# A change to a kernel

A Trainium2 kernel in raw Bass. Each change is traced through the code before it is run; then its result is given, and at the end why.

## The inputs

From the reference program:

~~~python
kernel_name = 'mk_adaln_d1_jaxref_r4_69b49a'
~~~

The reference program's inputs, by name, type and shape:

~~~text
L0_attn_out: float32 [4, 2048, 256]
L0_attn_Ww: float32 [256, 256]
L0_attn_Wr: float32 [256, 256]
L0_attn_decay: float32 [4]
L0_attn_log_alpha: float32 [4]
L0_ffn_w1_w: float32 [1024, 256]
L0_ffn_w1_s: float32 [1024]
L0_ffn_w2_w: float32 [1024, 256]
L0_ffn_w2_s: float32 [1024]
L0_ffn_h1_w: float32 [1024, 1024]
L0_ffn_h1_s: float32 [1024]
L0_ffn_h2_w: float32 [1024, 1024]
L0_ffn_h2_s: float32 [1024]
L0_ffn_w3_w: float32 [256, 1024]
L0_ffn_w3_s: float32 [256]
L0_c: float32 [4, 256]
L0_wmod: float32 [256, 1536]
~~~

## The kernel

This version passes the check below. Parts that the changes do not touch are left out, as marked.

~~~python
from contextlib import ExitStack
import numpy as np
import concourse.bass as bass
from concourse import mybir
F32 = mybir.dt.float32
F32R = mybir.dt.float32r
I32 = mybir.dt.int32
U16 = mybir.dt.uint16
ACT = mybir.ActivationFunctionType
ALU = mybir.AluOpType
AX = mybir.AxisListType
P = 128
B, T, D = 4, 2048, 256
H, DH, C = 4, 64, 64
HID = 1024
KT = D // P
HK = HID // P
NB = B // 2
NP = NB * (H // 2)
STEPS = T // C
TOK = NB * P
HB = C // 2
SB = 8
FS = SB - 1
FS_ROWS = {1: (7, 6), 2: (5, 4), 3: (3, 2, 1)}
# ... lines 26 to 31 stand in the diff
BLK_H2 = BLK_H1 + HK * HK
BLK_W3 = BLK_H2 + HK * HK
BLOCKS = BLK_W3 + HK * KT
SLOT = 8
SLOTS = BLOCKS // SLOT
UNIT_SLOTS = 2
CO_E, CO_DIST, CO_ID = 0, 1, 2
# ... lines 39 to 72 left out
def adaln_block(nc, x, wts, wv, wr, wmod, cT, scales, s3, decay, const, out):
    with ExitStack() as ctx:
        def sb(name, shape, dt=F32, c=ctx):
            return c.enter_context(nc.sbuf_tensor(name, [P] + list(shape), dt))
        def sem(name):
            return ctx.enter_context(nc.semaphore(name))
        def sems(name, n):
            return [sem(f"{name}{i}") for i in range(n)]
        main(nc, ctx, sb, sem, sems, x, wts, wv, wr, wmod, cT, scales, s3, decay, const, out)
def main(nc, ctx, sb, sem, sems, x, wts, wv, wr, wmod, cT, scales, s3, decay, const, out):
    pow_dram = nc.dram_tensor("decay_powers", (H, P), F32, kind="Internal").ap()
    duo = [ctx.enter_context(nc.psum_tensor(f"duo{i}", [P, 2, 512], F32)) for i in range(2)]
    solo = [ctx.enter_context(nc.psum_tensor(f"solo{i}", [P, 512], F32)) for i in range(2)]
    mlp = [ctx.enter_context(nc.psum_tensor(f"mlp{i}", [P, 512], F32)) for i in range(2)]
# ... lines 87 to 89 left out
    wv_sb = sb("wv_sb", [KT, D])
# ... lines 91 to 104 left out
    state = sb("state", [NP, 2, DH])
    rT = [sb(f"rT{i}", [NP, 2, C + 1]) for i in range(2)]
# ... lines 107 to 133 left out
    x_in, x_next = sem("x_in"), sem("x_next")
    decay_in, first_in, const_in, c_in, small_in = sem("decay_in"), sem("first_in"), sem("const_in"), sem("c_in"), sem("small_in")
    wmod_in, hi_in = sems("wmod_in", 2), sems("hi_in", SLOTS // UNIT_SLOTS)
    exp_ready, gamma_ready, pow_ready = sem("exp_ready"), sem("gamma_ready"), sem("pow_ready")
    pow_turned, pow_row, pow_out, pow_in, pow_full = sem("pow_turned"), sem("pow_row"), sem("pow_out"), sem("pow_in"), sem("pow_full")
    gate_done, gates_wide = sem("gate_done"), sem("gates_wide")
    rounded, checked, flag_col, flag_row, flag_set = sems("rounded", 2), sem("checked"), sem("flag_col"), sem("flag_row"), sem("flag_set")
    spread_done, mod_full, gates_spread, col_full = (sem(k) for k in (
        "spread_done", "mod_full", "gates_spread", "col_full"))
    shift_ready, gates_ready, cols_ready, near_tables, tables_ready, heads_ready, wr_ready = (sem(k) for k in (
        "shift_ready", "gates_ready", "cols_ready", "near_tables", "tables_ready", "heads_ready", "wr_ready"))
    pool_done, cleared, warm_set = sem("pool_done"), sem("cleared"), sem("warm_set")
    ident = con[:, CO_ID:CO_ID + P]
    st1 = sb("st1", [NB, 6])
    mv1 = sb("mv1", [NB, 2])
    ve1 = sb("ve1", [NB])
    rstd1 = sb("rstd1", [NB])
    h = sb("h", [NB, D])
    r = sb("r", [NB, D])
    ss = sb("ss", [NB * H])
# ... lines 154 to 166 stand in the diff
    sub_term = sb("sub_term", [2 * NP, SB])
    step_and_inv = sb("step_and_inv", [2, 2 * NP, HB])
    step_n, first_inv_t = (step_and_inv[:, i] for i in range(2))
    inv = sb("inv", [2 * NP, HB])
    diag = sb("diag", [2 * NP, C])
# ... lines 172 to 177 left out
    x1 = [sb(f"x1_{i}", [NB, D]) for i in range(2)]
# ... lines 179 to 182 left out
    xn2 = sb("xn2", [NB, D])
# ... lines 184 to 186 left out
    y = sb("y", [NB, D])
    unused = sb("unused", [1])
    w_full = sb("w_full", [SLOT, P])
    ln1_stats, ln1_mv, ln1_ve, ln1_rstd = sem("ln1_stats"), sem("ln1_mv"), sem("ln1_ve"), sem("ln1_rstd")
    h_mid, h_ready, sq_ready, ss_ready = sem("h_mid"), sem("h_ready"), sem("sq_ready"), sem("ss_ready")
    ss_floor, rinv_ready, r_ready, gah_ready, base_ready = (sem(k) for k in (
        "ss_floor", "rinv_ready", "r_ready", "gah_ready", "base_ready"))
# ... lines 194 to 199 stand in the diff
    low_ready, rows_ready, term_ready, sub_ready = sem("low_ready"), sem("rows_ready"), sem("term_ready"), sem("sub_ready")
    inv_ready, inv_t_ready, inv_moved, diag_ready = sem("inv_ready"), sem("inv_t_ready"), sem("inv_moved"), sem("diag_ready")
    step_full, step_ready, square_turned, square_ready = (sem(k) for k in (
        "step_full", "step_ready", "square_turned", "square_ready"))
    first_full, first_ready, rest_full = sem("first_full"), sem("first_ready"), sem("rest_full")
    mi_full, mi_ready, own_full, own_ready = sem("mi_full"), sem("mi_ready"), sem("own_full"), sem("own_ready")
    pred_full, inter_full, u_ready, vn_full, vn_ready, ds_full, state_ready = (sem(k) for k in (
        "pred_full", "inter_full", "u_ready", "vn_full", "vn_ready", "ds_full", "state_ready"))
    state_decayed = sem("state_decayed")
    o_state_ready, oT_ready, ao_full, ao_scaled, x1_ready = sem("o_state_ready"), sem("oT_ready"), sem("ao_full"), sem("ao_scaled"), sem("x1_ready")
    ln2_stats, ln2_mv, ln2_ve, ln2_rstd, xn2_ready = (sem(k) for k in (
        "ln2_stats", "ln2_mv", "ln2_ve", "ln2_rstd", "xn2_ready"))
    h2T_full, h2_ready, xh_ready, xl_ready = sem("h2T_full"), sem("h2_ready"), sem("xh_ready"), sem("xl_ready")
    l_full, l_act, l_ready = sems("l_full", 3), sems("l_act", 3), sems("l_ready", 3)
    prod_ready, l1_hi = sem("prod_ready"), sem("l1_hi")
    y_full, y_mid, y_ready = sems("y_full", NB), sems("y_mid", NB), sem("y_ready")
    y_out = sem("y_out")
    y_last = sems("y_last", NB)
    w_in = sem("w_in")
    y_half = sems("y_half", NB)
    layers = [(name, m, 0) for name in ("l1", "l2", "l3") for m in range(HK)]
    late = [("l3", m, 0) for m in range(HK)]
    def listed(first, columns, between):
        items = list(first)
# ... lines 224 to 246 stand in the diff
        ("intra", 0), ("fs", 0), ("fs", 1), ("fs", 2), ("fs", 3), ("expand", 0), ("far", 0), ("stats", 0, 1), ("check", 2), ("n", 1),
        ("warm", WARM_LINK), ("n", 2), ("warm", WARM_LINK), ("n", 3), ("heads", 1), ("warm", WARM_LINK), ("norm", 0, 1), ("round", 0), ("square", 0, 1), ("length", 0, 1),
        ("solve", 0), ("check", 3), ("unit", 0, 1), ("wr", 0), ("keys", 0), ("solve", 1), ("start", 0, 1), ("check", 4), ("round", 1), ("residual", 0), ("state", 0),
        ("gram", 1, 1), ("rg", 0, 1), ("intra", 0, 1), ("check", 5), ("fs", 0, 1), ("attn_out", 0), ("values", 0, 1), ("pred", 0, 1), ("warm_end", WARM_FLAG))]
    opening = [(*item, 0) for item in (
        ("norm2", 0), ("turn", 0), ("fs", 1), ("flag", 0), ("u", 0), ("flag", 1), ("ln2", 0), ("ln2", 1), ("parts", 0), ("residual", 0),
        ("round", 2), ("silu", 0))]
    second = listed([], layers[:2 * HK], {
        ("l1", 0): [("fs", 2, 0)],
        ("l1", 2): [("fs", 3, 0)],
        ("l1", 4): [("expand", 0, 0), ("far", 0, 0)],
        ("l1", 7): [("n", 1, 0), ("stats", 0, 1)],
        ("l2", 0): [("round", 3, 0), ("n", 2, 0), ("norm", 0, 1)],
# ... lines 260 to 265 left out
        ("l2", 7): [("round", 10, 0), ("values", 0, 1), ("norm2", 0, 1), ("gram", 0, 1), ("intra", 0, 1), ("residual", 0, 1)],
    })
    third = listed([], late + layers[:2 * HK], {
        ("l3", 0): [("round", 11, 0), ("fs", 0, 0)],
        ("l3", 1): [("round", 12, 0), ("pred", 0, 0), ("turn", 0, 0), ("u", 0, 0), ("fs", 1, 0)],
        ("l3", 2): [("round", 13, 0), ("fs", 2, 0)],
        ("l3", 3): [("fs", 3, 0)],
        ("l3", 4): [("ln2", 0, 0), ("expand", 0, 0), ("stats", 0, 1)],
        ("l3", 5): [("ln2", 1, 0)],
        ("l3", 6): [("n", 1, 0), ("far", 0, 0), ("norm", 0, 1), ("residual", 0, 1), ("square", 0, 1)],
        ("l3", 7): [("parts", 0, 0), ("silu", 0, 0), ("length", 0, 1), ("n", 2, 0), ("y", 0, 0), ("unit", 0, 1), ("y", 1, 0), ("n", 3, 0)],
        ("l1", 0): [("start", 0, 1)],
        ("l1", 2): [("gram", 0, 1), ("intra", 0, 1)],
# ... lines 279 to 288 stand in the diff
        return words.bitcast(U16).rearrange("p (n two) -> p two n", two=2)[:, 0, :]
    def walk(part, n, g, items):
        for name, k, ahead in items:
            a = n + ahead
            if isinstance(n, int):
                if (name, k, ahead) in late or name == "y":
                    happens = 2 <= n <= STEPS + 1
                elif name in ("l1", "l2", "norm2", "turn", "ln2", "parts", "silu"):
                    happens = 1 <= n <= STEPS
                else:
                    happens = a < STEPS
# ... lines 300 to 304 left out
    def begun(n, items):
        if items is mixed:
            return min(n + 2, STEPS) if isinstance(n, int) else n + 2
        return 3 if items is third else n + 1
# ... lines 309 to 311 left out
    def run(eng, step):
        step(1, 1, second)
        step(2, 0, third)
        passes = (STEPS - 5) // PASS
        with nc.Fori(0, passes, engines=(eng.engine,), hint_back_edge=True) as i:
            for j in range(PASS):
                step(PASS * i + 3 + j, (3 + j) % 2, mixed)
        for n in range(3 + PASS * passes, STEPS + 2):
            step(n, n % 2, mixed)
    def after(eng, semaphore, value):
        if not isinstance(value, int) or value > 0:
            eng.wait_ge(semaphore, value)
# ... lines 324 to 329 stand in the diff
        return y if second_one(a) else xin
    def h_of(a):
        return x1[1] if second_one(a) else h
    def turned_h(a):
        return mlp[0][:] if second_one(a) else duo[0][:, 0, :]
# ... lines 335 to 337 left out
        bank = mlp[e] if second_one(a) else duo[1][:, e, :]
        return bank[:, 0:NP * (C + 1)].rearrange("p (q n) -> p q n", n=C + 1)
    gated = [mlp[0], mlp[1], solo[0]]
    def nth(n, k):
        return HK * n - (HK - 1 - k)
# ... lines 343 to 350 left out
    unit = {key[:2]: u for u, key in enumerate(layers)} | {("y", b): 3 * HK + 2 * b for b in range(NB)}
    def units_done(m, u):
        return UNITS * m - (UNITS - 1 - u)
    def store_last(eng, c):
        for b in range(NB):
            eng.wait_ge(y_last[b], 1)
            eng.dma_start(tokens(out, c, STEPS - 1)[:, b:b + 1, :], y[half(c), b:b + 1, :]).then_inc(y_out, 16)
    with nc.Block() as block:
        @block.sync
        def _(sp):
# ... lines 361 to 364 left out
            def load_layers(m):
                for k in range(HK):
                    if k == 0:
                        after(sp, y_full[NB - 1], m - 1)
                    else:
                        sp.wait_ge(l_full[0], nth(m, k - 1))
                    load([(KT * i, w + KT * k, KT) for i, w in enumerate((BLK_W1, BLK_W2))])
                for k in range(HK):
                    if k == 0:
                        sp.wait_ge(l_full[0], nth(m, HK - 1))
                    else:
                        sp.wait_ge(l_full[1], nth(m, k - 1))
                    load([(0, BLK_H1 + HK * k, HK)])
            def load_late(m):
                for k in range(HK):
                    if k == 0:
                        sp.wait_ge(l_full[1], nth(m, HK - 1))
                    else:
                        sp.wait_ge(l_full[2], nth(m, k - 1))
                    load([(0, BLK_H2 + HK * k, HK)])
            def load_last(m):
                for k in range(NB):
                    if k == 0:
                        sp.wait_ge(l_full[2], nth(m, HK - 1))
# ... lines 389 to 393 left out
            def program(general):
                run(sp, lambda *args: step(general, *args))
# ... lines 396 to 401 left out
                sp.wait_ge(keys_in, 64 * (n + 1))
                for c in range(2):
                    sp.dma_start(last[C * c:C * c + 1], r[C * c + C - 1:C * c + C]).then_inc(last_in, 16)
            def move_inverse(a):
# ... lines 406 to 411 stand in the diff
            def attention(a, p):
                sp.wait_ge(base_ready, a + 1)
                if not isinstance(a, int) or a + 1 < STEPS:
                    load_tokens(a + 1)
                sp.wait_ge(r_ready, a + 1)
                keys(p)
# ... lines 418 to 429 stand in the diff
                        move_inverse(n + 1)
                    if not whole and n == STEPS + 1:
                        store_last(sp, 0)
                    else:
                        sp.wait_ge(y_ready, n - 1)
                        for c in range(2):
                            sp.dma_start(tokens(out, c, n - 2), y[half(c)]).then_inc(y_out, 16)
                if general and (whole or n <= STEPS):
# ... lines 438 to 443 stand in the diff
            sp.dma_start(con[:, CO_FIRST:CO_N], const[:, CO_FIRST:CO_N]).then_inc(const_in, 16)
            sp.wait_ge(wmod_in[1], 16)
            for i in range(SLOTS // UNIT_SLOTS):
                if i >= 2:
# ... lines 448 to 455 left out
                if i == 4:
                    sp.wait_ge(cleared, 1)
                    sp.wait_ge(r_ready, 1)
# ... lines 459 to 463 left out
            sp.wait_ge(r_ready, 2)
# ... lines 465 to 472 left out
            sp.wait_ge(y_out, 32 * (STEPS + 1))
        @block.gpsimd
        def _(pool):
            def rsqrt(dst, src, done):
                pool.tensor_tensor(dst[:], src[:], minus_half[:, 0:src.shape[1]], ALU.pow).then_inc(done, 1)
            def stats(a):
                pool.wait_ge(ln1_ve, a + 1)
                rsqrt(rstd1, ve1, ln1_rstd)
            def length(a):
# ... lines 482 to 487 left out
            def step(n, g, items):
                def part(name, k, a, p):
                    now = a + 1
                    if name == "round":
                        for u in ROUNDS_POOL.get(k, ()):
                            slot = slice(SLOT * u, SLOT * (u + 1))
                            pool.wait_ge(checked, u // UNIT_SLOTS + 1)
                            pool.tensor_copy(w_hi[:, slot, :], w_raw[:, slot, :]).then_inc(rounded[1], 1)
# ... lines 496 to 501 left out
                    if name == "residual":
                        if items is alone:
                            pool.wait_ge(gates_ready, NB)
                        if items is alone:
                            pool.wait_ge(r_ready, 2)
                        if items is opening:
                            pool.wait_ge(xl_ready, n)
                        pool.wait_ge(h_ready, now)
# ... lines 510 to 513 left out
                    if name == "rg":
                        if items is alone:
                            pool.wait_ge(heads_ready, 1)
                        pool.wait_ge(rT_ready, now)
                        pool.tensor_tensor(rg[:].rearrange("p (b q) c n -> p b (q c) n", b=NB),
                                           rT[p][:].rearrange("p (b q) c n -> p b (q c) n", b=NB)[:, :, :, 1:C + 1],
                                           head_decay[:].rearrange("p q c n -> p (q c) n").unsqueeze(1).to_broadcast([P, NB, H, C]),
                                           ALU.mult).then_inc(rg_ready, 1)
# ... lines 522 to 529 left out
                    if name == "l1":
                        pool.wait_ge(l1_hi, nth(n, k))
# ... lines 532 to 570 left out
        def _(act):
            def block_diagonal(a):
# ... lines 573 to 577 left out
                ins.then_inc(diag_ready, 1)
            def new_values(a):
                act.wait_ge(vn_full, a + 1)
                act.copy(vn[:].rearrange("p q e n -> p (q e n)"), solo[1][:]).then_inc(vn_ready, 1)
            def step(n, g, items):
                def part(name, k, a, p):
# ... lines 584 to 590 left out
                    if name == "round":
                        for u in ROUNDS_ACT.get(k, ()):
                            slot = slice(SLOT * u, SLOT * (u + 1))
                            act.wait_ge(checked, u // UNIT_SLOTS + 1)
                            act.copy(w_hi[:, slot, :], w_raw[:, slot, :]).then_inc(rounded[0], 1)
                    if name == "spread":
                        act.wait_ge(gate_done, 5)
                        act.copy(gate_cols[:].rearrange("p g k b n -> p (g k b) n"),
                                 gate_col[:].rearrange("p g k b -> p (g k b)").unsqueeze(2).to_broadcast([P, 2 * KT * B, C])).then_inc(gates_wide, 1)
                    if name == "gates":
                        for b in range(NB):
                            act.wait_ge(gates_spread, b + 1)
                            act.copy(mods[:, b, 2:4, :], mlp[b][:].rearrange("p (k d) -> p k d", k=2)).then_inc(gates_ready, 1)
                        act.wait_ge(cols_ready, 1)
# ... lines 605 to 611 stand in the diff
                    if name == "gram":
                        act.wait_ge(gram_full, now)
                        after(act, far_ready, a)
                        for e in range(2):
                            act.copy(gram[:, e], grams(a, e)[:, :, 0:C]).then_inc(gram_ready[e], 1)
                    if name == "n" and k == 3:
                        block_diagonal(a)
                    if name == "lead" or name == "solve" and k == 0:
                        act.wait_ge(own_full, now)
                        act.copy(vn[:].rearrange("p q e n -> p (q e n)"), solo[1][:]).then_inc(own_ready, 1)
                        act.wait_ge(mi_full, now)
                        act.activation(mi[:].rearrange("p k n -> p (k n)"), duo[0][:, 1, 2 * NP * HB:4 * NP * HB], ACT.Copy, scale=-1.0).then_inc(mi_ready, 1)
                    if name == "old":
                        act.wait_ge(inter_full, a)
                        act.copy(o_state[:].rearrange("p (b q) n -> p b (q n)", b=NB), duo[1][:, :, NP * DH:2 * NP * DH]).then_inc(o_state_ready, 1)
# ... lines 627 to 639 left out
                    if name == "l1":
                        act.wait_ge(l_full[0], nth(n, k))
                        if k >= 2:
                            act.wait_ge(prod_ready, nth(n, k - 2))
                        act.activation(gate[k % 2][:], gated[k % 3][:, 0:TOK], ACT.Silu,
                                       scale=scale_sb[:, 0, k:k + 1]).then_inc(l_act[0], 1)
                        for j in ([k - 1] if k > 0 else []) + ([k] if k == HK - 1 else []):
                            act.wait_ge(prod_ready, nth(n, j))
                            act.copy(act_hi[0][:, j, :], full[j % 3][:]).then_inc(l1_hi, 1)
                    if name in ("l2", "l3"):
                        layer, m = (1 if name == "l2" else 2), of_step(name, k, n)
                        act.wait_ge(l_full[layer], nth(m, k))
                        if k >= 2:
                            act.wait_ge(l_ready[layer], nth(m, k - 2))
                        else:
                            act.wait_ge(l_ready[layer - 1], nth(m, HK - 2 + k))
                        s = scale_sb[:, layer + 1, k:k + 1]
                        act.activation(full[k % 2][:], mlp[k % 2][:, 0:TOK], ACT.Gelu, scale=s)
                        act.activation(act_hi[layer % 2][:, k, :], mlp[k % 2][:, 0:TOK], ACT.Gelu, scale=s).then_inc(l_act[layer], 1)
                walk(part, n, g, items)
            act.dma_start(cT_sb[:], cT).then_inc(c_in, 16)
            act.dma_start(wmod_sb[:, :, 0:2 * D], wmod[:, :, 0:2 * D]).then_inc(wmod_in[0], 16)
# ... lines 662 to 665 left out
            act.dma_start(wmod_sb[:, :, 2 * D:6 * D], wmod[:, :, 2 * D:6 * D]).then_inc(wmod_in[1], 16)
# ... lines 667 to 672 left out
            act.activation(ca1[:, 1, :], duo[1][:, 1, D:2 * D], ACT.Identity, bias=1.0).then_inc(shift_ready, 1)
# ... lines 674 to 681 left out
        def _(dve):
# ... lines 683 to 693 left out
            def norm(name, nxt):
                a = nxt - 1
                if name == "stats":
                    if second_one(a):
                        dve.wait_ge(x_next, 32)
                    else:
                        dve.wait_ge(x_in, 32 * nxt - 32 if not isinstance(a, int) or a > 1 else 32)
                    norm_stats(x_of(a), st1, mv1, ve1, nxt, ln1_stats, ln1_mv, ln1_ve)
                if name == "norm":
# ... lines 703 to 705 left out
                    h_a, x_a = h_of(a), x_of(a)
# ... lines 707 to 712 left out
                    ins.then_inc(h_ready, 1)
                if name == "square":
                    dve.wait_ge(h_ready, nxt)
# ... lines 716 to 721 left out
                if name == "unit":
                    dve.wait_ge(rinv_ready, nxt)
                    dve.tensor_tensor(r[:].rearrange("p b (h d) -> p (b h) d", h=H), h_of(a)[:].rearrange("p b (h d) -> p (b h) d", h=H),
                                      rinv[:].unsqueeze(2).to_broadcast([P, NB * H, DH]), ALU.mult).then_inc(r_ready, 1)
# ... lines 726 to 737 left out
            def step(n, g, items):
                def low_part(layer, k):
                    dve.tensor_tensor(act_lo[layer % 2][:, k, :], full[k % 2][:], act_hi[layer % 2][:, k, :].bitcast(F32),
                                      ALU.subtract).then_inc(l_ready[layer], 1)
                def part(name, k, a, p):
# ... lines 743 to 754 left out
                            a = NPAIR + H + hp
                            ins = dve.tensor_scalar(wr_turned[:, hp, :], wr_turned[:, hp, :], gam[:, a:a + 1], None, ALU.mult)
                        ins.then_inc(wr_ready, 1)
                    if name == "start":
                        dve.wait_ge(rT_full, now)
# ... lines 760 to 765 stand in the diff
                        dve.tensor_tensor(by_head, by_head,
                                          tail_decay[:].unsqueeze(1).unsqueeze(3).to_broadcast([P, NB, H, DH]), ALU.mult).then_inc(kg_ready, 1)
                    if name == "intra":
                        if items is alone:
                            dve.wait_ge(tables_ready, 1)
                        dve.wait_ge(gram_ready[1], now)
                        for e in range(2):
                            ins = dve.tensor_tensor(intra[p][:, e], grams(a, e)[:, :, 1:C + 1], intra_mask[:, e].rearrange("p b q n -> p (b q) n"), ALU.mult)
                        ins.then_inc(intra_ready, 1)
                    if name == "u":
                        dve.wait_ge(v_ready, now)
                        dve.wait_ge(pred_full, a)
                        by_head = v[p][:].rearrange("p b (q e d) -> p e (b q) d", e=2, d=DH)
                        dve.tensor_tensor(by_head, by_head, duo[0][:, :, 0:NP * DH].rearrange("p e (q d) -> p e q d", q=NP), ALU.subtract).then_inc(u_ready, 1)
                    if name == "fs" and k == 0:
                        dve.wait_ge(near_ready, now)
                        dve.tensor_reduce(low[:], near[:].rearrange("p e q (a n) -> p (e q) n a", n=SB), AX.X, ALU.add).then_inc(low_ready, 1)
                        dve.tensor_copy(sub[:], con[:, CO_EYE:CO_EYE + SB].unsqueeze(1).to_broadcast([P, 2 * NP, SB])).then_inc(sub_ready, 1)
                    if name == "fs" and k > 0:
                        rows, at = {}, 0
# ... lines 786 to 816 left out
                    if name == "state":
# ... lines 818 to 822 left out
                        if items is alone:
                            dve.tensor_copy(o, outputs).then_inc(oT_ready, 1)
                            dve.tensor_copy(s, change).then_inc(state_ready, 1)
                        else:
# ... lines 827 to 829 left out
                            dve.tensor_tensor(s, s, change, ALU.add).then_inc(state_ready, 1)
                    if name == "attn_out":
# ... lines 832 to 834 left out
                        dve.tensor_tensor(xo[:], duo[1][:, 0, :].rearrange("p (b n) -> p b n", b=NB),
                                          ga, ALU.mult).then_inc(ao_scaled, 1)
                        dve.wait_ge(ao_scaled, now)
# ... lines 838 to 852 left out
                    if name == "l1":
                        dve.wait_ge(l_act[0], nth(n, k))
                        if k >= 3:
                            dve.wait_ge(l_ready[0], nth(n, k - 3))
                        up, s = gated[k % 3][:, TOK:2 * TOK], scale_sb[:, 1, k:k + 1]
                        dve.scalar_tensor_tensor(full[k % 3][:], up, s, gate[k % 2][:], ALU.mult, ALU.mult).then_inc(prod_ready, 1)
                    if name in ("l2", "l3"):
                        layer, m = (1 if name == "l2" else 2), of_step(name, k, n)
                        dve.wait_ge(l_act[layer], nth(m, k))
                        low_part(layer, k)
                    if name == "y":
# ... lines 864 to 867 left out
                        dve.tensor_tensor(y[:, k, :], mlp[k][:, 0:D], gbs[:, k, :], ALU.mult).then_inc(y_mid[k], 1)
# ... lines 869 to 930 left out
            dve.tensor_copy(pow_row_sb[0:H, :], solo[1][0:H, 0:P]).then_inc(pow_row, 1)
# ... lines 932 to 934 left out
            dve.tensor_scalar(ca1[:, 0, :], duo[1][:, 0, D:2 * D], 1.0, None, ALU.add).then_inc(shift_ready, 1)
# ... lines 936 to 945 left out
        def _(pe):
# ... lines 947 to 961 left out
            def old_state(b, hp, c, e):
                q, col = b * (H // 2) + hp, NP * DH + (2 * hp + c) * C
                return pe.matmul(duo[1][half(1 - e), b, col:col + C], state[half(e), q, c, :], rg[half(e), q, c, :], start=True, stop=True)
            def corner(m, e, q, c):
                return pe.matmul(solo[1][quarter(c, 1), q * P + DH * e:q * P + DH * e + DH], mi[quarter(c, 0), m, :],
# ... lines 967 to 970 left out
            def step(general, n, g, items):
                def weights_in(m, u):
                    pe.wait_ge(w_in, 32 * units_done(m, u))
                def product(dst, w, parts, is_first, is_last):
                    for i, part in enumerate(parts):
# ... lines 976 to 982 stand in the diff
                        if k == 2:
                            pe.wait_ge(v_ready, begun(n, items))
                        if k == 0:
                            if items is second:
                                pe.wait_ge(rounded[1], 4)
# ... lines 988 to 992 left out
                        if k >= 3:
                            pe.wait_ge(prod_ready, nth(n, k - 3))
                        if general:
                            weights_in(n, unit[name, k])
                        for i, w in enumerate((BLK_W1, BLK_W2)):
                            for j in range(KT):
                                mm = product(bank[:, i * TOK:(i + 1) * TOK], (w_hi[:, w + KT * k + j, :], w_full[:, KT * i + j, :]),
                                             (xh[:, j, :], xl[:, j, :]), j == 0, j == KT - 1)
                        mm.then_inc(l_full[0], 1)
                    if name in ("l2", "l3"):
# ... lines 1003 to 1028 stand in the diff
                    rows = slice(k * P, (k + 1) * P)
                    if k == 0 and js[0] == 0:
                        pe.wait_ge(l_act[2], nth(m, HK - 2))
                        if items is third:
                            pe.wait_ge(rounded[1], 9)
                    if k == 1 and js[0] == 0:
                        pe.wait_ge(l_act[2], nth(m, HK - 1))
                    for j in js:
                        if first_time:
                            pe.wait_ge(l_ready[2], nth(m, j))
                        u, first = unit["y", k] + j // (HK // 2), KT * (j % (HK // 2))
                        if general and first == 0:
                            weights_in(m, u)
                        w3 = w_hi[:, BLK_W3 + KT * j:BLK_W3 + KT * (j + 1), :].rearrange("p a n -> p (a n)")
                        w3_full = w_full[:, first:first + KT, :].rearrange("p a n -> p (a n)")
                        for i, part in enumerate((hi, lo)):
                            ops = (part[:, j, rows].bitcast(F32), w3_full) if general else (part[:, j, rows], w3)
                            mm = pe.matmul(mlp[k][:, 0:D], *ops, start=j == 0 and i == 0, stop=j == HK - 1 and i == 1)
                        if general and j == HK // 2 - 1:
                            mm.then_inc(y_half[k], 1)
                    if js[-1] == HK - 1:
# ... lines 1050 to 1057 stand in the diff
                        last_layer(0, True, range(HK - 1))
                    if name == "y" and k == 1 and not general:
                        last_layer(1, False, range(HK // 2))
                        last_layer(0, True, range(HK - 1, HK))
                        last_layer(1, False, range(HK // 2, HK))
                    if name == "gates":
                        pe.wait_ge(cols_ready, 1)
                        pe.wait_ge(gates_wide, 1)
                        for b in range(NB):
                            for i in range(2 * KT):
                                mm = pe.transpose(mlp[b][:, i * P:(i + 1) * P], gate_cols[:, i // KT, i % KT, 2 * b:2 * b + 2, :].rearrange("p b n -> p (b n)"), ident)
                            mm.then_inc(gates_spread, 1)
# ... lines 1070 to 1073 left out
                    if name == "flag" and k == 0:
                        pe.wait_ge(flag_col, 1)
                        pe.transpose(duo[1][0:1, 1, 0:P], any_low[:], ident).then_inc(flag_row, 1)
                    if name == "ready":
                        pe.wait_ge(small_in, 5 * 16)
                    if name == "tables":
# ... lines 1080 to 1082 left out
                        pe.matmul(solo[0][:, 0:H * C], con[:, CO_TURN:CO_TURN + P], flat, start=True, stop=True).then_inc(pow_full, 1)
                    if name == "heads" and k == 0:
                        flat = hank[:].rearrange("p h n -> p (h n)")
                        pe.matmul(solo[1][:, 0:H * C], con[:, CO_ROW:CO_ROW + P], flat, start=True, stop=True).then_inc(pow_full, 1)
                    if name == "start":
                        pe.wait_ge(h_ready, now)
                        if second_one(a):
                            pe.wait_ge(gates_ready, NB)
                        else:
                            after(pe, state_ready, a if items is second else a - 1)
# ... lines 1093 to 1099 stand in the diff
                            mm = pe.transpose(in_r[:, q * P:(q + 1) * P], r[:, b, hp * P:(hp + 1) * P], ident)
                        mm.then_inc(rT_full, 1)
# ... lines 1102 to 1116 stand in the diff
                        pe.wait_ge(rT_ready, now)
                        if second_one(a):
                            pe.wait_ge(hT_ready, now)
                        if items is second:
                            pe.wait_ge(ao_scaled, a)
                        for q, c, e in blocks:
                            mm = pe.matmul(grams(a, e)[half(c), q, :], rT[p][half(e), q, c, 0:C], rT[p][half(e), q, c, :], start=True, stop=True)
# ... lines 1124 to 1131 stand in the diff
                            mm = pe.matmul(duo[0][half(c), e, q * DH:(q + 1) * DH], rT[p][half(e), q, c, 0:C],
                                           state[half(e), q, c, :], start=True, stop=True)
                        mm.then_inc(pred_full, 1)
                    if name == "n":
                        pe.wait_ge(const_in, 16)
                        if k == 1:
                            pe.wait_ge(cross_ready, now)
                            pe.wait_ge(inv_ready, now)
                            if items is third:
                                pe.wait_ge(state_ready, a)
                        if k == 2:
                            pe.wait_ge(step_ready, now)
                            pe.wait_ge(inv_t_ready, now)
                            if items is third:
                                pe.wait_ge(ao_scaled, a)
# ... lines 1147 to 1149 left out
                        for m in range(2 * NP) if k == 1 else ():
                            for c in range(2):
                                mm = first_term(m, c, c)
                        for e, q, c, i in quarters if k > 1 else ():
                            rows, m = quarter(c, i), e * NP + q
                            if k == 2:
                                mm = square_and_term(m, rows)
                            if k == 3:
                                back = quarter(1 - c if items is mixed else c, i)
                                mm = pe.matmul(of_head(duo[1][back, 1, 0:2 * NP * HB])[:, m, :], square_t[rows, m, :], first_two[rows, m, :], start=True, stop=True)
                        mm.then_inc({1: step_full, 2: first_full, 3: rest_full}[k], 1)
# ... lines 1161 to 1180 left out
                    if name == "lead" or name == "solve" and k == 0:
# ... lines 1182 to 1187 left out
                        pe.wait_ge(diag_ready, now)
# ... lines 1189 to 1191 left out
                        else:
                            pe.wait_ge(rg_ready, a)
# ... lines 1194 to 1211 left out
                    if name == "solve" and k == 1:
# ... lines 1213 to 1215 left out
                        for e, q, c, i in quarters:
                            if i == 0:
                                mm = corner(e * NP + q, e, q, c)
                        mm.then_inc(vn_full, 1)
                    if name == "state":
# ... lines 1221 to 1225 left out
                        for q, c, e in blocks:
                            mm = pe.matmul(duo[0][half(e), c, NP * C + q * DH:NP * C + (q + 1) * DH], kg[p][half(c), q, e, :],
                                           vn[half(c), q, e, :], start=True, stop=True)
                        mm.then_inc(ds_full, 1)
                    if name == "attn_out":
# ... lines 1231 to 1233 left out
                        for b in range(NB):
                            for hp in range(H // 2):
                                mm = pe.matmul(duo[1][:, 0, b * D:(b + 1) * D], o_state[:, b * (H // 2) + hp, :], wr_turned[:, hp, :],
                                               start=hp == 0, stop=hp == H // 2 - 1)
                        mm.then_inc(ao_full, 1)
                    if name == "turn":
# ... lines 1240 to 1242 left out
                        for kt in range(KT):
                            for b in range(NB):
                                mm = pe.transpose(solo[1][:, (kt * NB + b) * P:(kt * NB + b + 1) * P], xn2[:, b, kt * P:(kt + 1) * P], ident)
                        mm.then_inc(h2T_full, 1)
                walk(part, n, g, items)
            def shift(b):
                for k in range(KT):
                    mm = pe.matmul(duo[1][:, b, :], scB[:, k, 2 * b:2 * b + 2, :].rearrange("p b n -> p (b n)"), wmod_sb[:, k, 0:2 * D],
# ... lines 1251 to 1262 left out
            for q, col in enumerate([c * D + k * P for c in (3, 4, 2, 5) for k in range(KT)]):
                for k in range(KT):
                    mm = pe.matmul(mlp[0][:, B * q:B * q + B], wmod_sb[:, k, col:col + P], scT[:, k, :], start=k == 0, stop=k == KT - 1)
# ... lines 1266 to 1306 left out
~~~

## The check

Each version is built for the chip and then run in the instruction-level simulator with its race detector on. The run must end, and the outputs must be finite and agree with the reference within bounds. A version can fail by a data race, a semaphore race, a deadlock, NaN or inf, wrong values, a read of memory that it has not written, or a refusal by the build. The simulator fills memory that was never written with NaN and refuses most reads of bytes that still belong to an earlier tile.

## Change 1, to the kernel above

~~~diff
--- before.py
+++ after.py
@@ -26,6 +26,10 @@
 FS_PARTS = len(FS_ROWS)
 MASKS = 3
 PASS = 12
+BETWEEN = 3
+SQ = 32
+SQS = P // SQ
+MOVES = 16 * SQS * SQS
 EPS = 1e-5
 BLK_W1, BLK_W2 = 0, HK * KT
 BLK_H1 = BLK_W2 + HK * KT
@@ -154,13 +158,14 @@
     ssm = sb("ssm", [NB * H])
     rinv = sb("rinv", [NB * H])
     base = [sb(f"base{i}", [NB, D]) for i in range(2)]
-    hT = sb("hT", [KT, NB, P])
+    hT = sb("hT", [NB, KT, P])
     v = [sb(f"v{i}", [NB, D]) for i in range(2)]
     kg = [sb(f"kg{i}", [NP, 2, DH]) for i in range(2)]
     gram = sb("gram", [2, NP, C])
     intra = [sb(f"intra{i}", [2, NP, C]) for i in range(2)]
     rg = sb("rg", [NP, 2, C])
     near, cross, far = (sb(k, [2, NP, C]) for k in ("near", "cross", "far"))
+    h_blocks, r_blocks = (t[:].rearrange("p e q n -> p (e q n)") for t in (near, cross))
     low = sb("low", [2 * NP, SB])
     sub = sb("sub", [2 * NP, SB])
     sub_rows = sb("sub_rows", [2 * NP * 2 * SB])
@@ -194,6 +199,7 @@
     hT_full, hT_ready, rT_full, rT_ready = (sem(k) for k in ("hT_full", "hT_ready", "rT_full", "rT_ready"))
     v_full, v_ready, kg_ready = sem("v_full"), sem("v_ready"), sem("kg_ready")
     keys_in, last_in = sem("keys_in"), sem("last_in")
+    h_turned, r_turned, hT_in, rT_in = sem("h_turned"), sem("r_turned"), sem("hT_in"), sem("rT_in")
     gram_full, intra_ready, rg_ready = sem("gram_full"), sem("intra_ready"), sem("rg_ready")
     gram_ready, silu_loaded = sems("gram_ready", 2), sem("silu_loaded")
     near_ready, cross_ready, far_ready = sem("near_ready"), sem("cross_ready"), sem("far_ready")
@@ -224,23 +230,21 @@
         for item in columns:
             items += [item] + between.get(item[:2], [])
         return items
-    mixed = listed([("rg", 0, 0), ("start", 0, 1)], late + layers[:2 * HK], {
-        ("l3", 0): [("norm2", 0, 0)],
-        ("l3", 1): [("values", 0, 1), ("pred", 0, 0), ("gram", 0, 1), ("turn", 0, 0), ("intra", 0, 1), ("u", 0, 0)],
-        ("l3", 2): [("fs", 0, 1)],
-        ("l3", 3): [("fs", 1, 1)],
-        ("l3", 4): [("fs", 2, 1)],
-        ("l3", 5): [("ln2", 0, 0), ("fs", 3, 1)],
-        ("l3", 6): [("ln2", 1, 0), ("expand", 0, 1)],
+    mixed = listed([("rg", 0, 0), ("norm2", 0, 0)], late + layers[:2 * HK], {
+        ("l3", 1): [("values", 0, 1), ("pred", 0, 0), ("gram", 0, 1), ("turn", 0, 0), ("intra", 0, 1), ("u", 0, 0), ("fs", 0, 1)],
+        ("l3", 2): [("fs", 1, 1), ("residual", 0, 1)],
+        ("l3", 3): [("fs", 2, 1)],
+        ("l3", 4): [("fs", 3, 1)],
+        ("l3", 5): [("ln2", 0, 0), ("expand", 0, 1)],
+        ("l3", 6): [("ln2", 1, 0)],
         ("l3", 7): [("parts", 0, 0), ("silu", 0, 0), ("y", 0, 0), ("y", 1, 0)],
-        ("l1", 7): [("lead", 0, 0), ("far", 0, 1), ("stats", 0, 2)],
-        ("l2", 0): [("old", 0, 0), ("norm", 0, 2)],
+        ("l1", 7): [("stats", 0, 2), ("lead", 0, 0), ("far", 0, 1)],
+        ("l2", 0): [("old", 0, 0), ("norm", 0, 2), ("flip", 0, 2)],
         ("l2", 1): [("keys", 0, 0)],
         ("l2", 2): [("join", 0, 0), ("square", 0, 2)],
         ("l2", 3): [("length", 0, 2)],
-        ("l2", 4): [("n", 3, 1), ("state", 0, 0)],
-        ("l2", 5): [("unit", 0, 2)],
-        ("l2", 6): [("attn_out", 0, 0), ("residual", 0, 2)],
+        ("l2", 4): [("n", 3, 1), ("unit", 0, 2), ("state", 0, 0), ("flip", 1, 2)],
+        ("l2", 6): [("attn_out", 0, 0)],
     })
     alone = [(*item, 0) if len(item) == 2 else item for item in (
         ("check", 0), ("ready", 0), ("start", 0), ("spread", 0), ("tables", 0), ("gram", 0), ("heads", 0), ("check", 1), ("values", 0), ("gates", 0), ("warm", WARM_CHAIN),
@@ -279,10 +283,10 @@
         ("l1", 7): [("solve", 0, 0), ("fs", 0, 1), ("fs", 1, 1)],
         ("l2", 0): [("old", 0, 0), ("values", 0, 1), ("keys", 0, 0), ("fs", 2, 1)],
         ("l2", 1): [("solve", 1, 0), ("fs", 3, 1), ("expand", 0, 1), ("stats", 0, 2)],
-        ("l2", 2): [("state", 0, 0), ("norm", 0, 2)],
+        ("l2", 2): [("state", 0, 0), ("norm", 0, 2), ("flip", 0, 2)],
         ("l2", 3): [("far", 0, 1), ("n", 1, 1), ("square", 0, 2)],
-        ("l2", 4): [("length", 0, 2), ("attn_out", 0, 0), ("residual", 0, 2)],
-        ("l2", 5): [("n", 2, 1), ("unit", 0, 2)],
+        ("l2", 4): [("length", 0, 2), ("attn_out", 0, 0)],
+        ("l2", 5): [("n", 2, 1), ("unit", 0, 2), ("flip", 1, 2)],
         ("l2", 7): [("n", 3, 1)],
     })
     def low_halves(words):
@@ -324,6 +328,8 @@
     def tokens(dram, c, t):
         rows = slice(t * C, (t + 1) * C) if isinstance(t, int) else bass.ds(t * C, C)
         return dram[c::2, rows, :].rearrange("b p d -> p b d")
+    def moved(a):
+        return not isinstance(a, int) or a > 3
     def second_one(a):
         return isinstance(a, int) and a == 1
     def x_of(a):
@@ -406,6 +412,22 @@
                 sp.wait_ge(inv_t_ready, a + 1)
                 for c in range(2):
                     sp.dma_start(first_inv_t[half(1 - c)], square_t[half(c)]).then_inc(inv_moved, 16)
+            def move_blocks(a, p):
+                sp.wait_ge(v_full, a)
+                sp.wait_ge(h_turned, a - 3)
+                blocks_of = h_blocks.rearrange("p (q c n) -> p q c n", q=NP, n=SQ)
+                for i in range(SQS):
+                    for c in range(SQS):
+                        to = hT[SQ * c:SQ * c + SQ].rearrange("p b k n -> p (b k) n")
+                        sp.dma_start(to[:, :, SQ * i:SQ * i + SQ], blocks_of[SQ * i:SQ * i + SQ, :, c, :]).then_inc(hT_in, 16)
+                sp.wait_ge(pred_full, a - 2)
+                sp.wait_ge(rg_ready, a - 2)
+                sp.wait_ge(r_turned, a - 3)
+                blocks_of = r_blocks.rearrange("p (q c n) -> p q c n", q=NP, n=SQ)
+                for i in range(SQS):
+                    at = 1 + SQ * (i % 2)
+                    for c in range(SQS):
+                        sp.dma_start(rT[p][SQ * c:SQ * c + SQ, :, i // 2, at:at + SQ], blocks_of[SQ * i:SQ * i + SQ, :, c, :]).then_inc(rT_in, 16)
             def load_tokens(t):
                 for c in range(2):
                     sp.dma_start(xin[half(c)], tokens(x, c, t)).then_inc(x_in, 16)
@@ -418,12 +440,12 @@
                 last_token(a)
             def step(general, n, g, items):
                 whole = not isinstance(n, int)
-                if items is mixed and (whole or n + 1 < STEPS):
-                    attention(n + 1, 1 - g)
                 if whole or 2 <= n <= STEPS + 1:
                     if general:
                         load_late(n - 1)
                         load_last(n - 1)
+                    if items is mixed and (whole or n + 1 < STEPS):
+                        attention(n + 1, 1 - g)
                     if items is third:
                         attention(n + 1, 1 - g)
                     if items is mixed and (whole or n + 1 < STEPS):
@@ -438,6 +460,8 @@
                     load_layers(n)
                 if items is second:
                     attention(n + 1, 1 - g)
+                if items in (third, mixed) and (whole or n + 2 < STEPS):
+                    move_blocks(n + 2, g)
             sp.dma_start(dec[:], decay).then_inc(decay_in, 16)
             sp.dma_start(con[:, 0:CO_FIRST], const[:, 0:CO_FIRST]).then_inc(first_in, 16)
             load_tokens(0)
@@ -605,7 +629,7 @@
                         act.wait_ge(small_in, 5 * 16)
                     if name == "start":
                         act.wait_ge(hT_full, now)
-                        act.copy(hT[:].rearrange("p k b n -> p (k b n)"), turned_h(a)).then_inc(hT_ready, 1)
+                        act.copy(hT[:].rearrange("p b k n -> p (b k n)"), turned_h(a)).then_inc(hT_ready, 1)
                     if name == "values":
                         act.wait_ge(v_full, now)
                         act.copy(v[p][:].rearrange("p b n -> p (b n)"), solo[0][:]).then_inc(v_ready, 1)
@@ -760,6 +784,14 @@
                         rT_cols, before = (rT[i][:].rearrange("p q c n -> p (q c) n") for i in (p, 1 - p))
                         dve.tensor_copy(rT_cols[:, :, 0:1], before[:, :, C:C + 1])
                         dve.tensor_copy(rT_cols[:, :, 1:C + 1], turned_r(a).rearrange("p (q n) -> p q n", n=C)).then_inc(rT_ready, 1)
+                    if name == "flip" and k == 0:
+                        dve.wait_ge(h_ready, now)
+                        dve.transpose(h_blocks, h[:].rearrange("p b d -> p (b d)")).then_inc(h_turned, 1)
+                    if name == "flip" and k == 1:
+                        dve.wait_ge(r_ready, now)
+                        dve.transpose(r_blocks, r[:].rearrange("p b d -> p (b d)")).then_inc(r_turned, 1)
+                        rT_cols, before = (rT[i][:].rearrange("p q c n -> p (q c) n") for i in (p, 1 - p))
+                        dve.tensor_copy(rT_cols[:, :, 0:1], before[:, :, C:C + 1]).then_inc(rT_ready, 1)
                     if name == "keys":
                         dve.wait_ge(keys_in, 64 * now)
                         by_head = kg[p][:].rearrange("p (b q) e d -> p b (q e) d", b=NB)
@@ -976,7 +1008,7 @@
                         general_ops = (w[1], part.bitcast(F32)) if general else (w[0], part)
                         mm = pe.matmul(dst, *general_ops, start=is_first and i == 0, stop=is_last and i == 1)
                     return mm
-                def layer(name, k):
+                def layer(name, k, js=range(HK)):
                     bank = gated[k % 3] if name == "l1" else mlp[k % 2]
                     m = of_step(name, k, n)
                     if name == "l1":
@@ -1003,26 +1035,28 @@
                         i = 1 if name == "l2" else 2
                         hi, lo = act_hi[(i - 1) % 2], act_lo[(i - 1) % 2]
                         w = (BLK_H1 if i == 1 else BLK_H2) + HK * k
-                        if k < 2:
-                            pe.wait_ge(prod_ready if i == 1 else l_act[i - 1], nth(m, HK - 2 + k))
-                        if k >= 2:
-                            pe.wait_ge(l_act[i], nth(m, k - 2))
-                        if general:
-                            weights_in(m, unit[name, k])
-                        if items is mixed and name == "l2" and k == 2 and (not isinstance(n, int) or n + 1 < STEPS):
-                            pe.wait_ge(inv_moved, 32 * n - 64)
-                        if items is second:
-                            pe.wait_ge(rounded[0], k + 1)
-                        if i == 2 and isinstance(n, int) and n == 2:
-                            if k < 5:
-                                pe.wait_ge(rounded[0], 9 + k)
-                            else:
-                                pe.wait_ge(rounded[1], k)
-                        for j in range(HK):
+                        if js[0] == 0:
+                            if k < 2:
+                                pe.wait_ge(prod_ready if i == 1 else l_act[i - 1], nth(m, HK - 2 + k))
+                            if k >= 2:
+                                pe.wait_ge(l_act[i], nth(m, k - 2))
+                            if general:
+                                weights_in(m, unit[name, k])
+                            if items is mixed and name == "l2" and k == 2 and (not isinstance(n, int) or n + 1 < STEPS):
+                                pe.wait_ge(inv_moved, 32 * n - 64)
+                            if items is second:
+                                pe.wait_ge(rounded[0], k + 1)
+                            if i == 2 and isinstance(n, int) and n == 2:
+                                if k < 5:
+                                    pe.wait_ge(rounded[0], 9 + k)
+                                else:
+                                    pe.wait_ge(rounded[1], k)
+                        for j in js:
                             if k == 0:
                                 pe.wait_ge(l_ready[i - 1], nth(m, j))
                             mm = product(bank[:, 0:TOK], (w_hi[:, w + j, :], w_full[:, j, :]), (hi[:, j, :], lo[:, j, :]), j == 0, j == HK - 1)
-                        mm.then_inc(l_full[i], 1)
+                        if js[-1] == HK - 1:
+                            mm.then_inc(l_full[i], 1)
                 def last_layer(k, first_time, js):
                     m = n - 1
                     hi, lo = act_hi[0], act_lo[0]
@@ -1050,8 +1084,15 @@
                         mm.then_inc(y_full[k], 1)
                 def part(name, k, a, p):
                     now = a + 1
-                    if name in ("l1", "l2", "l3"):
+                    paired = name == "l3" and k < 2 and items is mixed and not general
+                    if name in ("l1", "l2", "l3") and not paired:
                         layer(name, k)
+                    if paired and k == 0:
+                        layer("l3", 0, range(HK - 1))
+                    if paired and k == 1:
+                        layer("l3", 1, range(BETWEEN))
+                        layer("l3", 0, range(HK - 1, HK))
+                        layer("l3", 1, range(BETWEEN, HK))
                     if name == "y" and general:
                         last_layer(k, k == 0, range(HK))
                     if name == "y" and k == 0 and not general:
@@ -1093,7 +1134,7 @@
                         h_a, in_h, in_r = h_of(a), turned_h(a), turned_r(a)
                         for kt in range(KT):
                             for b in range(NB):
-                                mm = pe.transpose(in_h[:, (kt * NB + b) * P:(kt * NB + b + 1) * P], h_a[:, b, kt * P:(kt + 1) * P], ident)
+                                mm = pe.transpose(in_h[:, (b * KT + kt) * P:(b * KT + kt + 1) * P], h_a[:, b, kt * P:(kt + 1) * P], ident)
                         mm.then_inc(hT_full, 1)
                         pe.wait_ge(r_ready, now)
                         for q, (b, hp) in enumerate(pair_of):
@@ -1102,15 +1143,21 @@
                     if name == "values":
                         if items is alone:
                             pe.wait_ge(tables_ready, 1)
-                        pe.wait_ge(hT_ready, now)
+                        if items is not mixed:
+                            pe.wait_ge(hT_ready, now)
                         if items in (second, third):
                             pe.wait_ge(prod_ready, nth(n, HK - 3))
                         if items is mixed:
-                            pe.wait_ge(rT_ready, n + 1)
+                            pe.wait_ge(hT_in, MOVES * n - 2 * MOVES)
+                            pe.wait_ge(rT_in, MOVES * n - 2 * MOVES)
+                            pe.wait_ge(diag_ready, n + 1)
+                            pe.wait_ge(rT_ready, now)
                             pe.wait_ge(prod_ready, nth(n - 1, HK - 3))
+                            pe.wait_ge(ao_scaled, n)
+                            pe.wait_ge(state_ready, n)
                         for b in range(NB):
                             for kt in range(KT):
-                                mm = pe.matmul(solo[0][:, b * D:(b + 1) * D], hT[:, kt, b, :], wv_sb[:, kt, :], start=kt == 0, stop=kt == KT - 1)
+                                mm = pe.matmul(solo[0][:, b * D:(b + 1) * D], hT[:, b, kt, :], wv_sb[:, kt, :], start=kt == 0, stop=kt == KT - 1)
                         mm.then_inc(v_full, 1)
                     if name == "gram":
                         pe.wait_ge(const_in, 16)
@@ -1124,8 +1171,12 @@
                         mm.then_inc(gram_full, 1)
                     if name == "pred":
                         pe.wait_ge(const_in, 16)
-                        pe.wait_ge(hT_ready, now if items is alone else begun(n, items))
-                        pe.wait_ge(rT_ready, now if items is alone else begun(n, items))
+                        if items is mixed and isinstance(n, int):
+                            pe.wait_ge(ao_scaled, n)
+                            pe.wait_ge(state_ready, n)
+                        if items is not mixed:
+                            pe.wait_ge(hT_ready, now if items is alone else begun(n, items))
+                            pe.wait_ge(rT_ready, now if items is alone else begun(n, items))
                         if items is alone:
                             pe.wait_ge(state_ready, a)
                         for q, c, e in blocks:
~~~

### Trace

1. Hunks in order.
 - Constants: BETWEEN=3, SQ=32, SQS=4, MOVES=256.
 - `hT` becomes [NB, KT, P]. `h_blocks` and `r_blocks` alias `near` and `cross`, [128, 512] F32 each.
 - Four new semaphores: h_turned, r_turned, hT_in, rT_in.
 - `mixed` loses `start`; `norm2` moves ahead of l3 0; `residual` becomes ahead 1 at l3 2; `flip` 0 and 1 enter at ahead 2. `third` loses its ahead-2 `residual` and gains both flips.
 - SP gains `move_blocks`; `attention` in `mixed` moves behind the late loads.
 - ACT `start` and PE `start`/`values` follow the new hT order.
 - DVE gains the `flip` parts.
 - PE splits l3 0 and l3 1; `values` and `pred` get new waits. `moved` has no printed user.

2. Who supplies each token? `start` runs for tokens 0 to 3 (`third`, n=2, makes 3). Flip at n=2 makes token 4; at n=3, token 5; at n=29, token 31. SP calls move_blocks(4) in `third` and `move_blocks(n + 2, g)` for n=3..29. `values` at n=3 handles token 4, at n=30 token 31. No token is missed or doubled.

3. Counts. Each move makes 16 DMAs on hT_in and 16 on rT_in, 256 on each. At n=3 the wait is 768-512=256; at n=15, 3328; at n=30, 7168 = 28 moves. Tokens 4..31 are 28 moves. The next batch cannot top up a partial count: its hT DMAs wait `v_full, a`, which comes after the values matmul that followed the wait. Each wait needs the whole total, as the Trainium skill's DMA page asks.

4. Is the data right? The skill says the DVE transpose works on independent 32x32 blocks. So block output is out[32i+r, q, c, s] = in[32i+s, 128q+32c+r]. The DMA puts it at hT[32c+r, q, 32i+s] with q=(b,k), which is the full transpose. For rT, token row 32i+s goes to chunk i//2, column 1+32(i%2)+s: for i=3, chunk 1, columns 33..64. This matches the old copy of 1:C+1. Both sides of a DMA are [32,4,32], with partitions in dim 0 alone. PE start writes (b KT + kt), ACT copies flat, and values reads hT[:, b, kt]; these agree.

5. Can hT be overwritten while read? move_blocks(a) waits v_full ≥ a. Tokens 0..a-1 give a increments, so the previous values matmuls are complete. At a=4 this also covers ACT's last copy, through hT_ready. No conflict.

6. Can rT[p] be overwritten early? Its old token is a-2=n. pred for tokens 1..n gives pred_full n, and rg gives rg_ready n; both are awaited. Gram(n) precedes pred(n) on PE. In `mixed`, the DVE copy of column C for token n+1 incremented rT_ready to n+2, which values(n+1) waited for before pred(n). The r_turned wait also comes later in DVE order. The DMA writes columns 1..64 and the new copy writes column 0, so bytes are disjoint.

7. Does DVE read `before[:, :, C:C + 1]` before its DMA landed? Flip 1 at step n reads token n+1's rT. PE values at step n waited rT_in for token n+1; gram followed, ACT raised gram_ready, and DVE intra waited `gram_ready[1], now`. Intra stands earlier in the DVE list, so the landing is seen. Pool rg of token n has only `rT_ready` printed, but it stands a step after that token's gram; Pool's gram consumer is in left-out lines. PE's old gram also proves landing to anyone waiting gram_ready.

8. Scratch reuse. near is read by fs 0 on DVE; in `mixed` that is l3 1, and flip 0 is at l2 0. In `third`, fs 0 is at l1 7 and flip 0 at l2 2. cross is awaited by PE `n` 1, and in `third` that is at l2 3 with flip 1 at l2 5, behind n 2. DVE's step_full wait is left out. A new near or cross for token n+1 depends on gram(n+1), which followed both DMA totals, so the DMA reads are over. The Pool writer itself is not printed.

9. h reuse with the later residual: norm(n+2) writes h at l2 0 while residual(n+1) reads it. stats(n+2) waits x_in 32*(n+2). That load is issued inside attention(n+1), after `base_ready, a + 1` = n+2. So residual(n+1) is finished. Flip 0 waits h_ready; the next norm stands behind its stats, whose x_in load SP issues only after its `h_turned` wait in move_blocks.

10. r reuse: unit(n+2) overwrites r while keys(n+1) and last DMAs read it. The printed unit waits only rinv_ready. Such a guard was needed before too, and would sit in left-out lines; they decide this and cannot be judged. Attention now starts later, which would not expose a guard on keys_in or last_in.

11. Does the SP reorder make a cycle? At step n SP waits l_full[2] through l3 and then y progress; PE reaches these without token n+2. Then base_ready n+2 comes from residual at l3 2, whose h was made a step earlier. stats at l1 7 then gets x_in. load_layers(n) ends on l_full[1] of k=6, after which move_blocks waits r_turned from l2 4 and pred_full n. PE needs hT_in only in step n+1, at l3 1. load_late of step n+1 comes after move_blocks, whose waits do not depend on it. No loop closes.

12. PSUM. Mixed gram writes duo[1] and pred duo[0]. values waits diag_ready n+1 (block_diagonal(n) ran in step n-1), ao_scaled n and state_ready n, all from the preceding step. At n=3 these are 4, 3, 3, all reachable. At n=31 values is absent, and pred carries the ao_scaled and state_ready waits itself. solo[0] is guarded by prod_ready for k=5, 5%3=2.

13. Split l3. k=0 runs j 0..6 in mlp[0] with l_ready waits, then k=1 runs j 0..2 in mlp[1] after l_act of l2's last column. Then j=7 of k=0 waits l_ready 8, raises l_full[2], and k=1 finishes j 3..7. The start flag is set only at j=0, and the banks differ, so has_written bits are untouched between groups. Increments stay one per column. In general mode `paired` is false, so the w_full order is unchanged.

14. Removed hT_ready progress: it stops at 4. Printed mixed waits on it are gone from values and pred; `begun` is still used with v_ready, which reaches n+2. A leftover hT_full or hT_ready wait in unseen lines would hang, but none is printed. rT_ready keeps counting one per token through flip 1.

15. Legality: the transpose takes F32 [128,512] SBUF to SBUF, both dimensions multiples of 32. The skill names no dtype limit for the DVE block transpose. New SBUF bytes: none, since the blocks alias.

16. Weighing: no printed fault. The riskiest access is the DMA into rT[p] and out of cross; it is closed by `sp.wait_ge(pred_full, a - 2)` with the rg_ready and r_turned waits after it, and by values' rT_in wait before gram. The remaining risk is the unseen guard on r and unseen readers of near and cross, where a data race would be the likely form. The forecast is a pass.

Verdict before the run: it passes the check (chance of passing: 72 in 100).

### Result

The version passed the check. It also gave the right result on a Trainium2 chip.

## Why change 1 passed

A near version failed with a data race:

~~~text
PsumBankConflict: PSUM bank conflict (core 0): PE WRITE(duo1) and the earlier Activation READ(duo1) both use PSUM bank 3, partitions 64-95, and nothing orders them: the earlier instruction is Activation instruction #175 and engine PE is only synchronized with Activation instructions through #173.
Prior Instruction I-5230 : ACT Activation out=[dt.float32@diag_set+32:[[512, 128], [64, 8], [1, 32]]] in=[dt.float32@duo1_set+512:[[1024, 128], [1, 256]], 0, dt.float32@con_set+335:[[688, 128], [1, 1]], 0] func=ActivationFunctionType.Copy  update:S[diag_ready]++1
[cut]
~~~

From that version to this one:

~~~diff
--- before.py
+++ after.py
@@ -1151,5 +1151,6 @@
                             pe.wait_ge(hT_in, MOVES * n - 2 * MOVES)
                             pe.wait_ge(rT_in, MOVES * n - 2 * MOVES)
-                            pe.wait_ge(rT_ready, n + 1)
+                            pe.wait_ge(diag_ready, n + 1)
+                            pe.wait_ge(rT_ready, now)
                             pe.wait_ge(prod_ready, nth(n - 1, HK - 3))
                             pe.wait_ge(ao_scaled, n)
@@ -1176,5 +1177,5 @@
                         if items is not mixed:
                             pe.wait_ge(hT_ready, now if items is alone else begun(n, items))
-                        pe.wait_ge(rT_ready, now if items is alone else begun(n, items))
+                            pe.wait_ge(rT_ready, now if items is alone else begun(n, items))
                         if items is alone:
                             pe.wait_ge(state_ready, a)
~~~

The easiest break was PSUM, through a wait that left with `start`. `block_diagonal(n)` runs on ACT in step n-1, at `("n", 3, 1)`, and reads `duo1_set+512`, the second bank of duo1. In step n, `mixed` gram writes `duo[1][:, e, :]`, so its e=1 half returns to that bank. In the passing kernel `mixed` held `("start", 0, 1)`, and `values` waited `hT_ready, now`. ACT's copy for it stood behind `block_diagonal` on the in-order ACT queue, so the wait covered the read. Tokens made by `flip` have no such copy.

The new line is `pe.wait_ge(diag_ready, n + 1)`, before gram on PE: 4 at n=3, exactly block_diagonal(3)'s increment. The near version lacked it. Its `rT_ready` waits, n+1 in `values` and n+2 in `pred`, are raised by DVE and did not order PE behind that ACT read. Its message names ACT #175, whose update is `diag_ready`, with PE synchronized only through #173. The PE writer is likely gram's e=1 half; the message does not name it. That accesses of two engines to one bank and partitions need an order is the message's rule; the Trainium skill's PSUM page says the same and reports wrong data on the chip.

The moved data is held by full-count waits on `hT_in` and `rT_in`.

The trace in hindsight. Step 12 comes nearest: it counts `diag_ready` n+1 as reachable (4 at n=3) and places block_diagonal(n) in step n-1, but never says that this wait keeps gram off the bank ACT reads. Step 14 treats the removed `hT_ready` waits only as a possible hang, not as lost protection. Step 16 puts the main risk in the rT DMAs, so the pass was reached without its tightest point.

Step 13 is false in "waits l_ready 8": the wait is nth(m, 7) = 8m, and the paired path starts at n=3, so with m = n-1 it is 16 there.

The counts of step 3 recompute: 256, 3328, 7168. Steps 7, 8, 10 and 14 leaned on left-out lines; the pass settles for the checker the doubts about `r`, `near`, `cross` and leftover waits. The chip run gave right values.

To carry over. When a change takes a producer off one engine and drops the wait on its semaphore, list every earlier access of that engine that the wait also covered, PSUM reads included, and check that each is still ordered before the next write to the bank, for example by a new wait on that same engine's progress.
